# A change to a kernel

A Trainium2 kernel in raw Bass. Each change is traced through the code before it is run; then its result is given, and at the end why.

## The inputs

From the reference program:

~~~python
kernel_name = 'mk_seq_postln_d2_jaxref_r8_0a9ecb'
~~~

The reference program's inputs, by name, type and shape:

~~~text
L0_attn_hidden_states: float32 [8, 1024, 128]
L0_attn_ln_weight: float32 [128]
L0_attn_ln_bias: float32 [128]
L0_attn_k_weight: float32 [512, 128]
L0_attn_q_weight: float32 [512, 128]
L0_attn_bias: float32 [128]
L0_ffn_Wr: float32 [128, 8]
L0_ffn_br: float32 [8]
L0_ffn_W1: float32 [8, 128, 256]
L0_ffn_b1: float32 [8, 256]
L0_ffn_W2: float32 [8, 256, 128]
L0_ffn_b2: float32 [8, 128]
L1_attn_W_in: float32 [128, 512]
L1_attn_conv_w: float32 [256, 1, 4]
L1_attn_conv_b: float32 [256]
L1_attn_A_log: float32 [256, 16]
L1_attn_D: float32 [256]
L1_attn_W_x: float32 [256, 16]
L1_attn_W_dt: float32 [256, 256]
L1_attn_b_dt: float32 [256]
L1_attn_W_out: float32 [256, 128]
L1_ffn_Wg: float32 [128, 8]
L1_ffn_W1: float32 [8, 128, 512]
L1_ffn_W2: float32 [8, 512, 128]
~~~

## The kernel

This version passes the check below. Parts that the changes do not touch are left out, as marked.

~~~python
import math
from contextlib import ExitStack
import concourse.bass as bass
from concourse import mybir
CONSTS = 17
def build_layer_stack(
    nc: bass.Bass,
    x_in, ln_w, ln_b, k_w, q_w, l0_bias,
    wr, br, w1b, b1b, w2b, b2b,
    w_in, conv_w, conv_b, a_log, d_skip, w_x, w_dt, b_dt, w_out,
    wg, w1d, w2d,
    out,
):
# ... lines 14 to 17 left out
    P = 128
    NB, T, H = x_in.shape
    NT = T // P
    CH = 512
    NC_ = T // CH
    TPC = CH // P
    I = k_w.shape[0]
    NI = I // P
    E = wr.shape[1]
    FB = w1b.shape[2]
    NFB = FB // P
    DI = w_in.shape[1] // 2
    ND = DI // P
    NS = a_log.shape[1]
    TAPS = conv_w.shape[2]
# ... lines 33 to 37 left out
    S_MAX = 1.0 - 1e-6
# ... lines 39 to 43 left out
    with ctx:
        def sb(name, shape, dt=fp32):
            return ctx.enter_context(nc.sbuf_tensor(name, shape, dt))
        per, sems = {}, {}
# ... lines 48 to 51 left out
        def need(eng, name, b, k):
            if k or not isinstance(b, int) or b:
                eng.wait_ge(sems[name], b * per[name] + k)
        ident = sb("ident", [P, P])
        identb = sb("identb", [P, P], bf16)
        onesb = sb("onesb", [P, P], bf16)
        before = sb("before", [P, P], bf16)
# ... lines 59 to 66 left out
        knT = sb("knT", [P, I])
        qw = sb("qw", [P, NI, H])
        wr_s = sb("wr_s", [P, E])
# ... lines 70 to 73 left out
        win_s = sb("win_s", [P, 2 * DI])
# ... lines 75 to 78 left out
        wx_s = sb("wx_s", [P, ND, NS])
        wdt_s = sb("wdt_s", [P, ND, DI])
        bdt_s = sb("bdt_s", [P, ND])
# ... lines 82 to 94 left out
        XT1 = sb("XT1", [P, T])
# ... lines 96 to 103 left out
        SC, L1, L2 = of_a(0), of_a(1), of_a(2)
# ... lines 105 to 113 left out
        XS = sb("XS", [P, ND, TAPS - 1 + T])
        YX = XS[:, :, TAPS - 1:]
        ZS = sb("ZS", [P, ND, T])
        XA = sb("XA", [P, ND, T])
        DT = sb("DT", [P, ND, T])
        SP_ = hidden[:, :, :].rearrange("p a t -> p (a t)").rearrange("p (d t) -> p d t", d=ND)
        bsr = sb("bsr", [P, NT, NS])
        bs3 = sb("bs3", [P, NT, 3, NS], bf16)
        bs3T = sb("bs3T", [3 * NS, T], bf16)
# ... lines 123 to 128 left out
        half = sb("half", [P, 1])
# ... lines 130 to 140 left out
        PS = ctx.enter_context(nc.psum_tensor("PS", [P, 8, CH], fp32))
        Z0, GATE, ACC = 0, 2, 3
        YB, SPR = 4, 6
        g3T_ps = PS[:, 3, :].bitcast(bf16)
        bs3T_ps = PS[:, 5, :].bitcast(bf16)
        NJ = NC_ * E * NFB
# ... lines 147 to 157 stand in the diff
            ("x1_done", 1), ("x2_done", 1), ("x3_done", 1), ("x4_done", 1),
# ... lines 159 to 170 stand in the diff
            ("spread_done", NK), ("dA_done", NK), ("scan_done", NK), ("quad_done", NQ), ("y_acc_done", NQ),
            ("yx_done", ND), ("yz_done", ND), ("oC_ps_done", 2), ("yC_done", 1),
            ("x3T_ps_done", 2), ("x3T_done", 2), ("lgD_ps_done", 1), ("mD_done", 1), ("exD_done", 1),
            ("mask_done", 1), ("pos_ps_done", 1), ("put_done", 1), ("get_done", 1),
            ("scattered", 16 * NT), ("slots_loaded", 16), ("xdT_ps_done", 2), ("xdT_done", 2),
            ("g_ps_done", E), ("gelu_done", E), ("yD_ps_done", E), ("yD_done", 2), ("slots_stored", 16),
# ... lines 177 to 185 left out
        N_WEIGHTS = 23 + 2 * E
        W_ALL = 16 * N_WEIGHTS
        block = ctx.enter_context(nc.Block())
# ... lines 189 to 194 stand in the diff
            return ap[:, :].unsqueeze(1).to_broadcast([P, NT, n])
        def flat(ap):
            return ap.rearrange("p a b -> p (a b)")
        def schedule(eng, part):
            def turn(i, has_a, has_b, has_c, has_c1, has_d):
                a, b, c1 = i + 2, i + 1, i + 1
                if has_a:
# ... lines 202 to 228 stand in the diff
                if has_c1:
                    part("c_silu", c1)
# ... lines 231 to 248 stand in the diff
            with eng.Fori(1, NB - 2) as i:
                turn(i, True, True, True, True, True)
            turn(NB - 2, False, True, True, True, True)
            turn(NB - 1, False, False, True, False, True)
            part("mix_and_scan", None, None, None, NB - 1)
        @block.sync
        def _(sp):
            loads = [
# ... lines 257 to 260 left out
                (wr_s[:, :], wr), (w1b_s[:, :, :], w1b.rearrange("e d f -> d e f")),
# ... lines 262 to 276 left out
            for dst, src in loads:
                sp.dma_start(dst, src, allow_slow_non_contiguous=True).then_inc(weights_in, 16)
# ... lines 279 to 282 left out
            def part(what, b, c=None, a=None, d=None):
                if what == "load_x":
                    need(sp, "yA_done", b, 0)
                    sp.dma_start(X[:, :, :],
                                 x_in[bass.ds(b, 1), :, :].rearrange("o (k p) d -> p (o k) d", p=P))\
                        .then_inc(sems["x_loaded"], 16)
                elif what == "d_slots":
                    need(sp, "scattered", b, 16 * NT)
                    sp.dma_start(XD[:, :, :], slot_x.rearrange("(e p) d -> p e d", p=P))\
                        .then_inc(sems["slots_loaded"], 16)
                elif what == "d_ffn":
                    need(sp, "yD_done", b, 2)
                    sp.dma_start(slot_y.rearrange("(e p) d -> p e d", p=P), YD[:, :, :])\
                        .then_inc(sems["slots_stored"], 16)
                elif what == "mix_and_scan" and d is not None:
                    need(sp, "x4_done", d, 1)
                    sp.dma_start(out[bass.ds(d, 1), :, :].rearrange("o (k p) d -> p (o k) d", p=P),
                                 YD[:, :, :]).then_inc(sems["out_stored"], 16)
# ... lines 301 to 303 left out
        def _(pool):
# ... lines 305 to 332 left out
            def affine(a, n):
                if n == 0:
                    need(pool, "xh_done", a, 1)
                    g.tensor_tensor(out=XL[:, :, :], in0=XL[:, :, :], in1=per_token(lnw_bc, H), op=ALU.mult)\
                        .then_inc(sems["pA"], 1)
                elif n == 1:
                    need(pool, "pA", a, 1)
                    g.tensor_tensor(out=XL[:, :, :], in0=XL[:, :, :], in1=per_token(lnb_bc, H), op=ALU.add)\
                        .then_inc(sems["xln_done"], 1)
                else:
                    g.tensor_tensor(out=X[:, :, :], in0=X[:, :, :], in1=per_token(bias_bc, H), op=ALU.add)\
                        .then_inc(sems["pA"], 1)
            def sum_quad(c, q):
                h0 = QUAD * q % N_H
                for r in range(1, QUAD):
                    need(pool, "scan_done", c, QUAD * q + r + 1)
                    if r > 1:
                        need(pool, "pC", c, (QUAD - 2) * q + r - 1)
                    g.tensor_tensor(out=HS[:, h0, :], in0=HS[:, h0, :], in1=HS[:, h0 + r, :], op=ALU.add)\
                        .then_inc(sems["pC" if r < QUAD - 1 else "quad_done"], 1)
            def part(what, b, c=None, a=None, d=None):
                if what == "mix_and_scan":
                    for q in range(LEAD // QUAD, NQ):
                        if c is not None:
                            sum_quad(c, q)
                            if q == NQ // ND + 1:
# ... lines 359 to 375 stand in the diff
                    for t in range(NT):
                        g.indirect_dma_start(
                            out=slot_x, out_offset=bass.IndirectOffsetOnAxis(ap=put_i[:, t:t + 1], axis=0),
                            in_=X3[:, t, :], in_offset=None, bounds_check=SLOTS - 1, oob_is_err=False)\
                            .then_inc(sems["scattered"], 16)
                elif what == "d_ffn":
                    need_apart(pool, "slots_stored", b, 16)
                    need(pool, "get_done", b, 1)
                    for t in range(NT):
                        g.indirect_dma_start(
                            out=XD[:, t, :], out_offset=None, in_=slot_y,
                            in_offset=bass.IndirectOffsetOnAxis(ap=get_i[:, t:t + 1], axis=0))\
                            .then_inc(sems["gathered"], 16)
            schedule(pool, part)
        @block.scalar
        def _(act):
            s = nc.scalar
            LOG_EXP = "natural_log_exp_and_others"
            def inv_root(dst, tmp, src, scale, bias, out_bias, step, b, k):
                s.activation(tmp, src, ACT.Ln, bias=bias, scale=scale).then_inc(sems[step], 1)
# ... lines 396 to 400 left out
            s.activation(nega[:, :, :], nega[:, :, :], ACT.Exp).then_inc(setup_a, 1)
            s.activation(SQ[:, 0:NI, :], kn[:, :, :], ACT.Square).then_inc(setup_a, 1)
            act.wait_ge(setup_v, 3)
            s.activation(ln2[:, 0:NI], n2[:, 0:NI], ACT.Ln, scale=N2_SCALE).then_inc(setup_a, 1)
            act.wait_ge(setup_a, 3)
            s.activation(rn[:, 0:NI], ln2[:, 0:NI], ACT.Exp, bias=rnb[:, 0:1], scale=-0.5).then_inc(setup_a, 1)
            act.wait_ge(setup_pe, 1)
            s.activation(knT[:, :], PS[:, 6, :], ACT.Copy).then_inc(setup_a, 1)
# ... lines 409 to 412 left out
            def copy_turned(dst, bank, b, ps_name, done):
                for c in range(NC_):
                    need(act, ps_name, b, c + 1)
                    s.activation(dst[:, c * CH:(c + 1) * CH], PS[:, bank + c, :], ACT.Copy)\
                        .then_inc(sems[done], 1)
            def decay(c, k):
                d, n_ = k // NS, k % NS
                if n_ == 0:
                    need(act, "dt_done", c, d + 1)
                if k >= N_A:
                    need(act, "scan_done", c, k - N_A + 1)
                s.activation(dA[:, k % N_A, :], DT[:, d, :], ACT.Exp, scale=nega[:, d, n_:n_ + 1])\
                    .then_inc(sems["dA_done"], 1)
            def part(what, b, c=None, a=None, d=None):
                if what == "mix_and_scan":
                    if c is not None:
                        need(act, "dt_done", c, ND)
                    for j in range(NJ):
                        if b is not None:
# ... lines 432 to 434 left out
                                need(act, "hg_done", b, j - 1)
                            s.activation(HR[:, j % 2, :], PS[:, Z0 + j % 2, :], ACT.Relu,
# ... lines 437 to 444 stand in the diff
                            rstd(S1, "A", a, 1, eps_a, 1)
                        if a is not None and j == A_AT + 10:
                            need(act, "xln_done", a, 1)
                            s.activation(SQA, XL[:, :, :], ACT.Square).then_inc(sems["sqA_done"], 1)
                        if a is not None and j == A_AT + 12:
                            need(act, "n2_done", a, 1)
                            inv_root(rn[:, :], ln2[:, :], n2[:, :], N2_SCALE, 0.0, rnb[:, 0:1], "aA", a, 2)\
                                .then_inc(sems["rn_done"], 1)
                    if b is not None:
                        copy_acc(b, 1)
                elif what == "scan_ahead":
                    if c.start == 0:
                        decay(b, 0)
                        decay(b, 1)
                    for k in c:
                        decay(b, k + 2)
                elif what == "log_exp_table":
                    s.preload_act_table_set(LOG_EXP)
# ... lines 463 to 466 left out
                elif what == "a_turn":
                    copy_turned(XT1, 2, b, "qT_ps_done", "qT_done")
                elif what == "a_scores":
                    h = c
                    need(act, "clip_done", b, 2 * (h + 1))
                    s.activation(L1[:, h], SC[:, h], ACT.Ln, bias=1.0)
# ... lines 473 to 497 stand in the diff
                elif what == "b_route":
                    need(act, "mB_done", b, 1)
                    s.activation(S1["w2"][:, :], S1["m2"][:, :], ACT.Exp).then_inc(sems["exB_done"], 1)
                    need(act, "g3T_ps_done", b, 1)
                    s.activation(g3T[:, :], g3T_ps[0:3 * E, :], ACT.Copy).then_inc(sems["g3T_done"], 1)
                elif what == "c_turn":
# ... lines 504 to 518 stand in the diff
                    for d in range(ND):
# ... lines 520 to 538 stand in the diff
                    need(act, "mD_done", b, 1)
                    s.activation(S2["ex"][:, :, :], S2["lg"][:, :, :], ACT.Exp).then_inc(sems["exD_done"], 1)
                elif what == "d_ffn":
                    for h in range(2):
                        need(act, "xdT_ps_done", b, h + 1)
                        s.activation(XDT[:, h * CH:(h + 1) * CH], PS[:, 4 + h, :], ACT.Copy)\
# ... lines 545 to 551 left out
                    for h in range(2):
                        need(act, "yD_ps_done", b, TPC * (h + 1))
                        s.activation(flat(YD[:, TPC * h:TPC * (h + 1), :]), PS[:, 4 + h, :], ACT.Copy)\
                            .then_inc(sems["yD_done"], 1)
            def copy_acc(b, h):
                need(act, "oB_acc_done", b, E * NFB * (h + 1))
                s.activation(OT[:, h, :], PS[:, ACC, :], ACT.Copy).then_inc(sems["oT_done"], 1)
            schedule(act, part)
        @block.vector
        def _(dve):
            v = nc.vector
            count = {}
            def step(ins, name, b):
                count[name] = count.get(name, 0) + 1
                ins.then_inc(sems[name], 1)
                need(dve, name, b, count[name])
# ... lines 568 to 579 left out
            def norm_out(small, dst, src, block_name, b, k, done, chunks=range(NC_)):
# ... lines 581 to 584 left out
                if chunks.stop == NC_:
                    ins.then_inc(sems[done], 1)
            def pick(S, mx, oh, name, b):
                step(v.tensor_reduce(mx[:, :], S["lg"][:, :, :], AX, ALU.max), name, b)
                step(v.tensor_tensor(out=S["t8a"][:, :, :], in0=S["lg"][:, :, :], in1=per_tile(mx), op=ALU.is_equal),
                     name, b)
                step(v.tensor_tensor(out=S["t8b"][:, :, :], in0=S["t8a"][:, :, :], in1=per_token(first, E),
                                     op=ALU.mult), name, b)
                step(v.tensor_reduce(S["ms"][:, :], S["t8b"][:, :, :], AX, ALU.max), name, b)
                step(v.tensor_tensor(out=oh[:, :, :], in0=S["t8b"][:, :, :], in1=per_tile(S["ms"]), op=ALU.is_equal),
                     name, b)
            def split3(dst, rest, src, name, b):
                step(v.tensor_copy(dst[0], src), name, b)
                step(v.tensor_tensor(out=rest, in0=src, in1=dst[0], op=ALU.subtract), name, b)
                step(v.tensor_copy(dst[1], rest), name, b)
                step(v.tensor_tensor(out=rest, in0=rest, in1=dst[1], op=ALU.subtract), name, b)
# ... lines 601 to 607 stand in the diff
            v.tensor_reduce(ms[:, 0:NI], SQ[:, 0:NI, :], AX, ALU.add).then_inc(setup_v, 1)
            dve.wait_ge(setup_v, 2)
            v.tensor_scalar(n2[:, 0:NI], ms[:, 0:NI], 1e-24, None, ALU.max).then_inc(setup_v, 1)
            dve.wait_ge(setup_a, 4)
            for i in range(NI):
                ins = v.tensor_scalar(kn[:, i, :], kn[:, i, :], rn[:, i:i + 1], None, ALU.mult)
# ... lines 614 to 629 left out
            def scan(c, k):
                if k < NK:
                    need(dve, "dA_done", c, k + 1)
                    need(dve, "spread_done", c, k + 1)
                    if k >= N_H:
                        need(dve, "y_acc_done", c, k // QUAD - N_H // QUAD + 1)
                    v.tensor_tensor_scan(HS[:, k % N_H, :], dA[:, k % N_A, :],
                                         flat(PS[:, SPR:SPR + 2, :]), 0.0, ALU.mult, ALU.add)\
                        .then_inc(sems["scan_done"], 1)
                if k == NS + QUAD:
                    skip_and_y(c, 0)
                elif k == NK + QUAD:
                    skip_and_y(c, ND - 1)
                    need(dve, "yx_done", c, ND)
                    v.tensor_tensor(out=YX[:, ND - 1, :], in0=YX[:, ND - 1, :], in1=ZS[:, ND - 1, :],
                                    op=ALU.mult).then_inc(sems["yz_done"], 1)
# ... lines 646 to 659 left out
            def a_norm(a, n):
# ... lines 661 to 666 left out
                elif n == 11:
                    need(dve, "sqA_done", a, 1)
                    step(v.tensor_reduce(ms[:, :], SQA, AX, ALU.add), "vA", a)
                    v.tensor_scalar(n2[:, :], ms[:, :], 1e-24, None, ALU.max).then_inc(sems["n2_done"], 1)
                elif n in (13, 14):
                    need(dve, "rn_done", a, 1)
                    for t in range(TPC * (n - 13), TPC * (n - 12)):
                        ins = v.tensor_scalar(XL[:, t, :], XL[:, t, :], rn[:, t:t + 1], None, ALU.mult)
                    if n == 14:
                        ins.then_inc(sems["qn_done"], 1)
            def part(what, b, c=None, a=None, d=None):
# ... lines 678 to 684 stand in the diff
                            if j >= 2:
                                need(dve, "oB_acc_done", b, j - 1)
                            v.tensor_tensor(out=HG[:, j % 2, :], in0=HR[:, j % 2, :], in1=PS[:, GATE, :],
                                            op=ALU.mult).then_inc(sems["hg_done"], 1)
                        if d is not None and 0 <= j - D_AT < 2 * NC_:
                            d_out(d, j - D_AT)
                        if a is not None and j >= A_AT:
                            a_norm(a, j - A_AT)
                    if d is not None:
                        assert count.pop("vD") == per["vD"]
                elif what == "scan_ahead":
                    for k in c:
                        scan(b, k)
                elif what == "c_norm":
# ... lines 699 to 707 left out
                    assert count.pop("vC") == per["vC"]
                elif what == "b_out":
                    for h in range(NC_):
                        need(dve, "oB_ps_done", b, h + 1)
                        ins = v.tensor_tensor(out=flat(X1[:, TPC * h:TPC * (h + 1), :]), in0=PS[:, h, :],
                                              in1=flat(X1[:, TPC * h:TPC * (h + 1), :]), op=ALU.add)
# ... lines 714 to 716 left out
                    norm_out(S1, X2, X1, "B", b, 1, "x2_done")
                    assert count.pop("vB") == per["vB"]
# ... lines 719 to 739 stand in the diff
                                              AX, ALU.add)
                    step(ins, "vA", b)
# ... lines 742 to 744 left out
                    for t in range(NT):
                        h, r = t // TPC, t % TPC
                        ins = v.scalar_tensor_tensor(out=XL[:, t, :], in0=PS[:, 2 + h, r * P:(r + 1) * P],
                                                     scalar=rn[:, t:t + 1], in1=X[:, t, :],
                                                     op0=ALU.mult, op1=ALU.add)
# ... lines 750 to 755 stand in the diff
                    S, m = S1, "vB"
                    need(dve, "lgB_ps_done", b, 1)
                    step(v.tensor_tensor(out=S["lg"][:, :, :], in0=PS[:, 2, 0:NT * E].rearrange("p (t e) -> p t e", e=E),
                                         in1=per_token(br_bc, E), op=ALU.add), m, b)
                    pick(S, S["m1"], S["oh1"], m, b)
                    step(v.scalar_tensor_tensor(out=S["lg"][:, :, :], in0=S["oh1"][:, :, :], scalar=-3.0e38,
                                                in1=S["lg"][:, :, :], op0=ALU.mult, op1=ALU.add), m, b)
# ... lines 763 to 766 left out
                    step(v.tensor_scalar(S["w1"][:, :], S["w2"][:, :], 1.0, None, ALU.add), m, b)
                    step(v.reciprocal(S["w1"][:, :], S["w1"][:, :]), m, b)
                    step(v.tensor_tensor(out=S["w2"][:, :], in0=S["w2"][:, :], in1=S["w1"][:, :], op=ALU.mult), m, b)
                    v.tensor_tensor(out=S["t8a"][:, :, :], in0=S["oh1"][:, :, :], in1=per_tile(S["w1"]), op=ALU.mult)
                    step(v.tensor_tensor(out=S["t8b"][:, :, :], in0=S["oh2"][:, :, :], in1=per_tile(S["w2"]),
                                         op=ALU.mult), m, b)
                    step(v.tensor_tensor(out=S["t8a"][:, :, :], in0=S["t8a"][:, :, :], in1=S["t8b"][:, :, :],
                                         op=ALU.add), m, b)
                    split3([g3[:, :, i, :] for i in range(3)], S["t8b"][:, :, :], S["t8a"][:, :, :], m, b)\
# ... lines 776 to 782 stand in the diff
                            ins = v.scalar_tensor_tensor(out=XA[:, d, :], in0=XS[:, d, k:k + T],
                                                         scalar=cw_s[:, d, k:k + 1], in1=XA[:, d, :],
                                                         op0=ALU.mult, op1=ALU.add)
                            if k < TAPS - 1:
# ... lines 787 to 805 stand in the diff
                    step(v.tensor_copy(S["lg"][:, :, :], PS[:, 6, 0:NT * E].rearrange("p (t e) -> p t e", e=E)), m, b)
                    pick(S, S["m1"], S["oh1"], m, b)
# ... lines 808 to 810 left out
                    step(v.tensor_tensor(out=S["t8a"][:, :, :], in0=S["oh1"][:, :, :], in1=per_token(base128, E),
                                         op=ALU.mult), m, b)
                    step(v.tensor_reduce(S["slot"][:, :], S["t8a"][:, :, :], AX, ALU.add), m, b)
                elif what == "d_slots":
                    S, m = S2, "vD"
                    need(dve, "pos_ps_done", b, 1)
                    step(v.tensor_tensor(out=S["t8b"][:, :, :], in0=S["oh1"][:, :, :],
# ... lines 818 to 834 left out
        def _(pe):
# ... lines 836 to 843 left out
            def turn(b, src, bank, done, wait_name, wait_k):
                need(pe, wait_name, b, wait_k)
                for t in range(NT):
                    h, r = t // TPC, t % TPC
                    ins = m.transpose(PS[:, bank + h, r * P:(r + 1) * P], src[:, t, :], ident[:, :])
                    if r == TPC - 1:
                        ins.then_inc(sems[done], 1)
            def logits(b, xT, w, bank, xT_done, done):
                need(pe, xT_done, b, 2)
                for t in range(NT):
                    ins = m.matmul(PS[:, bank, t * E:(t + 1) * E], xT[:, t * P:(t + 1) * P], w[:, :],
                                   start=True, stop=True)
                ins.then_inc(sems[done], 1)
# ... lines 857 to 894 left out
            def scan_step(c, k):
                if k >= QUAD + 2 and (k - QUAD - 2) % QUAD == 0 and k - 2 < NK + QUAD:
                    sum_states(c, (k - QUAD - 2) // QUAD)
                if k + 1 < NK:
                    spread(c, k + 1)
                if k == NK + QUAD + 1:
                    need(pe, "yz_done", c, ND)
                    for t in range(NT):
                        h, r = t // TPC, t % TPC
                        for i in range(ND):
                            ins = m.matmul(PS[:, 6 + h, r * P:(r + 1) * P], YX[:, i, t * P:(t + 1) * P],
                                           wout_s[:, i, :], start=(i == 0), stop=(i == ND - 1))
                        if r == TPC - 1:
                            ins.then_inc(sems["oC_ps_done"], 1)
            def part(what, b, c=None, a=None, d=None):
                if what == "mix_and_scan":
                    if b is not None:
# ... lines 912 to 914 left out
                    for j in range(NJ):
                        if b is not None:
                            if j + 1 < NJ:
                                up(b, j + 1)
                            if j:
                                down(b, j - 1)
# ... lines 921 to 927 stand in the diff
                    if c.start == 0:
                        need(pe, "bs3T_done", b, 1)
                        need(pe, "vrel_done", b, 4)
                        spread(b, 0)
                    for k in c:
                        scan_step(b, k)
                elif what == "b_out":
                    for h in range(NC_):
                        need(pe, "oT_done", b, h + 1)
                        for r in range(TPC):
                            ins = m.transpose(PS[:, h, r * P:(r + 1) * P], OT[:, h, r * P:(r + 1) * P],
# ... lines 939 to 955 stand in the diff
                    for h in range(NC_):
                        need(pe, "bpow_done", b, h + 1)
                        for r in range(TPC):
                            for i in range(NI):
                                ins = m.matmul(PS[:, 2 + h, r * P:(r + 1) * P], L1[:, h, i, r * P:(r + 1) * P],
                                               qw[:, i, :], start=(i == 0), stop=(i == NI - 1))
# ... lines 962 to 969 stand in the diff
                                          g3[:, t].rearrange("p a e -> p (a e)"), identb[:, :])
                    ins.then_inc(sems["g3T_ps_done"], 1)
                elif what == "c_turn":
# ... lines 973 to 1012 stand in the diff
                    logits(b, XT2, wg_s, 6, "x3T_done", "lgD_ps_done")
                elif what == "d_slots":
# ... lines 1015 to 1067 left out
~~~

## The check

Each version is built for the chip and then run in the instruction-level simulator with its race detector on. The run must end, and the outputs must be finite and agree with the reference within bounds. A version can fail by a data race, a semaphore race, a deadlock, NaN or inf, wrong values, a read of memory that it has not written, or a refusal by the build. The simulator fills memory that was never written with NaN and refuses most reads of bytes that still belong to an earlier tile.

## Change 1, to the kernel above

~~~diff
--- before.py
+++ after.py
@@ -147,11 +147,13 @@
         NK = ND * NS
         QUAD = 4
         NQ = NK // QUAD
-        LEAD = 8
-        D_AT, A_AT = 1, 6
+        LEAD, EXTRA = 4, 4
+        D_AT, A_AT = 7, 12
+        T2_SCALE = 2.0 / math.pi * (2.0 / math.pi) ** 0.125
+        T2_BIAS = 0.5 * (2.0 / math.pi) ** 0.125
         for name, n in (
             ("x_loaded", 16), ("out_stored", 16),
-            ("vA", 6), ("vB", 22), ("vC", 12), ("vD", 20),
+            ("vA", 7), ("vB", 22), ("vC", 12), ("vD", 20),
             ("aA", 8), ("aB", 1), ("aC", 3), ("aD", 1), ("pA", 2), ("pC", NQ * (QUAD - 2)),
             ("mvA_done", 2), ("mvB_done", 1), ("mvC_done", 1), ("mvD_done", 1),
             ("rstdA_done", 2), ("rstdB_done", 1), ("rstdC_done", 1), ("rstdD_done", 1),
@@ -159,12 +161,12 @@
             ("xh_done", 1), ("xln_done", 1), ("sqA_done", 1),
             ("n2_done", 2), ("rn_done", 2), ("qn_done", 1), ("qT_ps_done", 2), ("qT_done", 2),
             ("s_ps_done", 4), ("clip_done", 4), ("logs_done", 2), ("dlog_done", 2), ("atan_done", 2),
-            ("t4_done", 2), ("bpow_done", 2), ("xo_ps_done", 2), ("sqX_done", 2), ("yA_done", 1),
+            ("t4_done", 1), ("bpow_done", 2), ("xo_ps_done", 2), ("sqX_done", 2), ("yA_done", 1),
             ("x1T_ps_done", 2), ("x1T_done", 2), ("lgB_ps_done", 1), ("mB_done", 1), ("exB_done", 1),
             ("g3_done", 1), ("g3T_ps_done", 1), ("g3T_done", 1),
             ("z_ps_done", NJ), ("relu_done", NJ), ("gate_ps_done", 2 * E),
             ("hg_done", NJ), ("oB_acc_done", NJ), ("oT_done", 2), ("oB_ps_done", 2), ("yB_done", 1),
-            ("x2T_ps_done", 2), ("x2T_done", 2), ("xz_ps_done", 8), ("xs_done", 4), ("zs_done", 4),
+            ("x2T_ps_done", 2), ("x2T_done", 2), ("xs_ps_done", 4), ("z_in_ps_done", 4), ("xs_done", 4), ("zs_done", 4),
             ("silz_done", 1), ("conv_done", ND), ("xa_done", ND),
             ("dt_ps_done", 4), ("abs_done", 4), ("vrel_done", 4), ("sp_done", ND), ("dt_done", ND),
             ("bs_ps_done", 1), ("bs3_done", 1), ("bs3T_ps_done", 1), ("bs3T_done", 1),
@@ -189,6 +191,9 @@
         def need_apart(eng, name, b, k):
             eng.wait_ge(consts_done, CONSTS)
             need(eng, name, b, k)
+        def scans_beside(j):
+            before_j, after_j = (LEAD + n + min(n // 2, EXTRA) for n in (j, j + 1))
+            return range(before_j, after_j)
         def per_tile(ap):
             return ap[:, :].unsqueeze(2).to_broadcast([P, NT, E])
         def per_token(ap, n):
@@ -202,27 +207,30 @@
                     part("load_x", a)
                 part("mix_and_scan", b if has_b else None, i if has_c else None, a if has_a else None,
                      i - 1 if not isinstance(i, int) or i >= 1 else None)
+                if has_a:
+                    part("a_turn", a)
                 if has_c:
                     part("c_norm", i)
                 if has_b:
                     part("b_out", b)
-                if has_a:
-                    part("a_turn", a)
                 if has_d:
                     part("d_turn", i)
                 if has_a:
                     part("a_scores", a, 0)
-                if has_d:
-                    part("d_route", i)
                 if has_c1:
                     part("c_turn", c1)
                 if has_d:
+                    part("d_route", i)
+                if has_a:
+                    part("a_scores", a, 1)
+                if has_d:
                     part("d_slots", i)
                 if has_a:
-                    part("a_scores", a, 1)
+                    part("a_atanh", a, 0)
                 if has_c1:
                     part("c_in", c1)
                 if has_a:
+                    part("a_atanh", a, 1)
                     part("a_angle", a)
                 if has_d:
                     part("d_ffn", i)
@@ -231,18 +239,23 @@
                 if has_a:
                     part("a_mix", a)
                 part("log_exp_table", None)
+                if has_a:
+                    part("a_out", a, 0)
                 if has_c1:
-                    part("c_delta", c1)
+                    part("c_delta", c1, 0)
                 if has_a:
-                    part("a_out", a)
+                    part("a_out", a, 1)
+                    part("b_turn", a)
+                if has_c1:
+                    part("c_delta", c1, 1)
+                if has_a:
+                    part("b_logits", a)
                 if has_c1:
                     part("scan_ahead", c1, range(0, LEAD // 2))
                 if has_a:
-                    part("b_turn", a)
+                    part("b_route", a)
                 if has_c1:
                     part("scan_ahead", c1, range(LEAD // 2, LEAD))
-                if has_a:
-                    part("b_route", a)
             turn(-2, True, False, False, False, False)
             turn(-1, True, True, False, True, False)
             turn(0, True, True, True, True, True)
@@ -359,17 +372,17 @@
                                 need(pool, "yx_done", c, 1)
                                 g.tensor_tensor(out=YX[:, 0, :], in0=YX[:, 0, :], in1=ZS[:, 0, :], op=ALU.mult)\
                                     .then_inc(sems["yz_done"], 1)
-                        if a is not None and 0 <= q - LEAD // QUAD - 1 < 3:
-                            affine(a, q - LEAD // QUAD - 1)
-                elif what == "scan_ahead":
-                    for q in range(c.start // QUAD, c.stop // QUAD):
+                        if a is not None and q >= NQ - 3:
+                            affine(a, q - NQ + 3)
+                elif what == "scan_ahead" and c.stop == LEAD:
+                    for q in range(0, LEAD // QUAD):
                         sum_quad(b, q)
                 elif what == "c_delta":
-                    for d in range(ND):
-                        need(pool, "sp_done", b, d + 1)
-                        need(pool, "vrel_done", b, NC_ * (d + 1))
-                        g.tensor_tensor(out=DT[:, d, :], in0=DT[:, d, :], in1=SP_[:, d, :], op=ALU.add)\
-                            .then_inc(sems["dt_done"], 1)
+                    d = c
+                    need(pool, "sp_done", b, d + 1)
+                    need(pool, "vrel_done", b, NC_ * (d + 1))
+                    g.tensor_tensor(out=DT[:, d, :], in0=DT[:, d, :], in1=SP_[:, d, :], op=ALU.add)\
+                        .then_inc(sems["dt_done"], 1)
                 elif what == "d_slots":
                     need(pool, "put_done", b, 1)
                     g.tensor_tensor(out=held_p[:, :], in0=bias_bc[:, 0:1], in1=bias_bc[:, 0:1], op=ALU.add)
@@ -437,8 +450,10 @@
                                          bias=b1_s[:, e, f:f + 1]).then_inc(sems["relu_done"], 1)
                             if j == E * NFB + 1:
                                 copy_acc(b, 0)
-                        if c is not None and j + LEAD + 2 < NK:
-                            decay(c, j + LEAD + 2)
+                        if c is not None:
+                            for k in scans_beside(j):
+                                if k + 2 < NK:
+                                    decay(c, k + 2)
                         if d is not None and j == D_AT + 1:
                             rstd(S2, "D", d, 1, eps_l, 1)
                         if a is not None and j == A_AT + 1:
@@ -473,25 +488,27 @@
                     s.activation(L2[:, h], SC[:, h], ACT.Ln, bias=1.0, scale=-1.0)\
                         .then_inc(sems["logs_done"], 1)
                 elif what == "a_angle":
+                    s.preload_act_table_set("sigmoid_and_others")
                     for h in range(NC_):
                         need(act, "dlog_done", b, h + 1)
                         s.activation(L2[:, h], L1[:, h], ACT.Tanh, scale=0.25).then_inc(sems["aA"], 1)
                         need(act, "aA", b, 3 + 2 * h)
                         s.activation(SC[:, h], L2[:, h], ACT.Arctan).then_inc(sems["atan_done"], 1)
                         need(act, "atan_done", b, h + 1)
-                        s.activation(L1[:, h], SC[:, h], ACT.Square, bias=half[:, 0:1], scale=2.0 / math.pi)\
+                        s.activation(L1[:, h], SC[:, h], ACT.Square, bias=half[:, 0:1], scale=T2_SCALE)\
                             .then_inc(sems["aA"], 1)
-                        need(act, "aA", b, 4 + 2 * h)
-                        s.activation(L2[:, h], L1[:, h], ACT.Square).then_inc(sems["t4_done"], 1)
-                elif what == "a_mix":
+                        if h == 0:
+                            need(act, "aA", b, 4)
+                            s.activation(L2[:, h], L1[:, h], ACT.Square).then_inc(sems["t4_done"], 1)
+                elif what == "a_out" and c == 0:
                     for h in range(NC_):
                         need(act, "xo_ps_done", b, h + 1)
                         s.activation(flat(SQ[:, TPC * h:TPC * (h + 1), :]), PS[:, 2 + h, :], ACT.Square)\
                             .then_inc(sems["sqX_done"], 1)
-                elif what == "a_out":
                     need(act, "n2_done", b, 2)
                     inv_root(rn[:, :], ln2[:, :], n2[:, :], N2_SCALE, 0.0, rnb[:, 0:1], "aA", b, 7)\
                         .then_inc(sems["rn_done"], 1)
+                elif what == "a_out":
                     rstd(S1, "A", b, 2, eps_l, 8)
                 elif what == "b_turn":
                     copy_turned(XT1, 0, b, "x1T_ps_done", "x1T_done")
@@ -504,15 +521,10 @@
                     need(act, "lgD_ps_done", b, 0)
                     copy_turned(XT2, 4, b, "x2T_ps_done", "x2T_done")
                 elif what == "c_in":
-                    k = 0
-                    for h in range(NC_):
-                        for d in range(2 * ND):
-                            need(act, "xz_ps_done", b, k + 1)
-                            dst = (XS[:, d, TAPS - 1 + h * CH:TAPS - 1 + (h + 1) * CH] if d < ND
-                                   else ZS[:, d - ND, h * CH:(h + 1) * CH])
-                            s.activation(dst, PS[:, 4 + k % 4, :], ACT.Copy)\
-                                .then_inc(sems["xs_done" if d < ND else "zs_done"], 1)
-                            k += 1
+                    for k in range(2 * NC_):
+                        need(act, "z_in_ps_done", b, k + 1)
+                        s.activation(ZS[:, k // NC_, k % NC_ * CH:(k % NC_ + 1) * CH], PS[:, 4 + k, :], ACT.Copy)\
+                            .then_inc(sems["zs_done"], 1)
                 elif what == "c_silu":
                     need(act, "zs_done", b, 4)
                     s.activation(ZS[:, :, :], ZS[:, :, :], ACT.Silu).then_inc(sems["silz_done"], 1)
@@ -520,19 +532,19 @@
                         need(act, "conv_done", b, d + 1)
                         s.activation(XA[:, d, :], XA[:, d, :], ACT.Silu).then_inc(sems["xa_done"], 1)
                 elif what == "c_delta":
-                    k = 0
-                    for d in range(ND):
-                        for h in range(NC_):
-                            need(act, "dt_ps_done", b, k + 1)
-                            s.activation(SP_[:, d, h * CH:(h + 1) * CH], PS[:, 4 + k, :], ACT.Abs,
-                                         bias=bdt_s[:, d:d + 1]).then_inc(sems["abs_done"], 1)
-                            k += 1
-                        need(act, "abs_done", b, k)
-                        s.activation(SP_[:, d, :], SP_[:, d, :], ACT.Exp, scale=-1.0).then_inc(sems["aC"], 1)
-                        need(act, "aC", b, d + 1)
-                        s.activation(SP_[:, d, :], SP_[:, d, :], ACT.Ln, bias=1.0).then_inc(sems["sp_done"], 1)
-                    need(act, "bs3T_ps_done", b, 1)
-                    s.activation(bs3T[:, :], bs3T_ps[0:3 * NS, :], ACT.Copy).then_inc(sems["bs3T_done"], 1)
+                    d = c
+                    for h in range(NC_):
+                        k = NC_ * d + h
+                        need(act, "dt_ps_done", b, k + 1)
+                        s.activation(SP_[:, d, h * CH:(h + 1) * CH], PS[:, 4 + k, :], ACT.Abs,
+                                     bias=bdt_s[:, d:d + 1]).then_inc(sems["abs_done"], 1)
+                    need(act, "abs_done", b, NC_ * (d + 1))
+                    s.activation(SP_[:, d, :], SP_[:, d, :], ACT.Exp, scale=-1.0).then_inc(sems["aC"], 1)
+                    need(act, "aC", b, d + 1)
+                    s.activation(SP_[:, d, :], SP_[:, d, :], ACT.Ln, bias=1.0).then_inc(sems["sp_done"], 1)
+                    if d == ND - 1:
+                        need(act, "bs3T_ps_done", b, 1)
+                        s.activation(bs3T[:, :], bs3T_ps[0:3 * NS, :], ACT.Copy).then_inc(sems["bs3T_done"], 1)
                 elif what == "d_turn":
                     copy_turned(XT2, 4, b, "x3T_ps_done", "x3T_done")
                 elif what == "d_route":
@@ -601,7 +613,7 @@
                 return v.tensor_copy(dst[2], rest)
             v.memset(eps_a[:, :], 1e-12)
             v.memset(eps_l[:, :], 1e-5)
-            v.memset(half[:, :], 0.5)
+            v.memset(half[:, :], T2_BIAS)
             v.memset(rnb[:, :], RN_BIAS).then_inc(setup_v, 1)
             dve.wait_ge(setup_a, 2)
             v.tensor_scalar(nega[:, :, :], nega[:, :, :], -1.0, None, ALU.mult)
@@ -678,7 +690,8 @@
                 if what == "mix_and_scan":
                     for j in range(NJ):
                         if c is not None:
-                            scan(c, j + LEAD)
+                            for k in scans_beside(j):
+                                scan(c, k)
                         if b is not None:
                             need(dve, "gate_ps_done", b, j // NFB + 1)
                             need(dve, "relu_done", b, j + 1)
@@ -719,21 +732,26 @@
                 elif what == "a_scores":
                     h = c
                     for u in (2 * h, 2 * h + 1):
-                        i2 = 2 * (u % 2)
+                        i2, bank = 2 * (u % 2), 2 - 2 * (u % 2)
                         need(dve, "s_ps_done", b, u + 1)
-                        v.tensor_scalar(SC[:, h, i2:i2 + 2, :], PS[:, i2:i2 + 2, :], S_MAX, -S_MAX,
+                        v.tensor_scalar(SC[:, h, i2:i2 + 2, :], PS[:, bank:bank + 2, :], S_MAX, -S_MAX,
                                         ALU.min, ALU.max).then_inc(sems["clip_done"], 1)
+                elif what == "a_atanh":
+                    h = c
                     need(dve, "logs_done", b, h + 1)
                     v.tensor_tensor(out=L1[:, h], in0=L1[:, h], in1=L2[:, h], op=ALU.subtract)\
                         .then_inc(sems["dlog_done"], 1)
                 elif what == "a_mix":
                     for h in range(NC_):
-                        need(dve, "t4_done", b, h + 1)
-                        v.tensor_scalar(SC[:, h], SC[:, h], 2.0 / math.pi, 0.5, ALU.mult, ALU.add)
+                        if h == 0:
+                            need(dve, "t4_done", b, 1)
+                        else:
+                            need(dve, "aA", b, 6)
+                            step(v.tensor_tensor(out=L2[:, h], in0=L1[:, h], in1=L1[:, h], op=ALU.mult), "vA", b)
                         step(v.tensor_tensor(out=L2[:, h], in0=L2[:, h], in1=L2[:, h], op=ALU.mult), "vA", b)
-                        v.tensor_tensor(out=L1[:, h], in0=L2[:, h], in1=SC[:, h], op=ALU.mult)\
-                            .then_inc(sems["bpow_done"], 1)
-                elif what == "a_out":
+                        v.scalar_tensor_tensor(out=L1[:, h], in0=SC[:, h], scalar=math.pi / 4, in1=L2[:, h],
+                                               op0=ALU.add, op1=ALU.mult).then_inc(sems["bpow_done"], 1)
+                elif what == "a_out" and c == 0:
                     for h in range(NC_):
                         need(dve, "sqX_done", b, h + 1)
                         ins = v.tensor_reduce(ms[:, TPC * h:TPC * (h + 1)], SQ[:, TPC * h:TPC * (h + 1), :],
@@ -750,6 +768,7 @@
                     ins.then_inc(sems["yA_done"], 1)
                     need(dve, "yA_done", b, 1)
                     norm_in(S1, XL, "A", b)
+                elif what == "a_out":
                     norm_out(S1, X1, XL, "A", b, 2, "x1_done")
                     assert count.pop("vA") == per["vA"]
                 elif what == "b_route":
@@ -776,7 +795,11 @@
                         .then_inc(sems["g3_done"], 1)
                 elif what == "c_in":
                     for d in range(ND):
-                        need(dve, "xs_done", b, 2 * ND)
+                        for h in range(NC_):
+                            need(dve, "xs_ps_done", b, NC_ * d + h + 1)
+                            step(v.tensor_copy(XS[:, d, TAPS - 1 + h * CH:TAPS - 1 + (h + 1) * CH],
+                                               PS[:, 4 + NC_ * d + h, :]), "xs_done", b)
+                    for d in range(ND):
                         step(v.tensor_scalar(XA[:, d, :], XS[:, d, 0:T], cw_s[:, d, 0:1], cb_s[:, d:d + 1],
                                              ALU.mult, ALU.add), "vC", b)
                         for k in range(1, TAPS):
@@ -787,19 +810,20 @@
                                 step(ins, "vC", b)
                             else:
                                 ins.then_inc(sems["conv_done"], 1)
+                    count.pop("xs_done")
                 elif what == "c_delta":
-                    k = 0
-                    for d in range(ND):
-                        for h in range(NC_):
-                            need(dve, "abs_done", b, k + 1)
-                            v.tensor_scalar(DT[:, d, h * CH:(h + 1) * CH], PS[:, 4 + k, :], bdt_s[:, d:d + 1],
-                                            0.0, ALU.add, ALU.max).then_inc(sems["vrel_done"], 1)
-                            k += 1
-                    need(dve, "bs_ps_done", b, 1)
-                    step(v.tensor_copy(bsr[:, :, :], PS[:, 4, 0:NT * NS].rearrange("p (t n) -> p t n", n=NS)),
-                         "vC", b)
-                    split3([bs3[:, :, i, :] for i in range(3)], bsr[:, :, :], bsr[:, :, :], "vC", b)\
-                        .then_inc(sems["bs3_done"], 1)
+                    d = c
+                    for h in range(NC_):
+                        k = NC_ * d + h
+                        need(dve, "abs_done", b, k + 1)
+                        v.tensor_scalar(DT[:, d, h * CH:(h + 1) * CH], PS[:, 4 + k, :], bdt_s[:, d:d + 1],
+                                        0.0, ALU.add, ALU.max).then_inc(sems["vrel_done"], 1)
+                    if d == ND - 1:
+                        need(dve, "bs_ps_done", b, 1)
+                        step(v.tensor_copy(bsr[:, :, :],
+                                           PS[:, 4, 0:NT * NS].rearrange("p (t n) -> p t n", n=NS)), "vC", b)
+                        split3([bs3[:, :, i, :] for i in range(3)], bsr[:, :, :], bsr[:, :, :], "vC", b)\
+                            .then_inc(sems["bs3_done"], 1)
                 elif what == "d_route":
                     S, m = S2, "vD"
                     need(dve, "lgD_ps_done", b, 1)
@@ -921,7 +945,8 @@
                                 if j % NFB == 0:
                                     gate(b, j)
                         if c is not None:
-                            scan_step(c, j + LEAD)
+                            for k in scans_beside(j):
+                                scan_step(c, k)
                     if b is not None:
                         down(b, NJ - 1)
                 elif what == "scan_ahead":
@@ -939,17 +964,18 @@
                                               ident[:, :])
                         ins.then_inc(sems["oB_ps_done"], 1)
                 elif what == "a_turn":
+                    need(pe, "oT_done", b, 0)
                     turn(b, XL, 2, "qT_ps_done", "qn_done", 1)
                 elif what == "a_scores":
                     h = c
                     need(pe, "yB_done", b, 0)
                     for u in (2 * h, 2 * h + 1):
-                        i2 = 2 * (u % 2)
+                        i2, bank = 2 * (u % 2), 2 - 2 * (u % 2)
                         need(pe, "qT_done", b, 2)
                         if u >= 2:
                             need(pe, "clip_done", b, u - 1)
                         for i in range(i2, i2 + 2):
-                            ins = m.matmul(PS[:, i, :], knT[:, i * P:(i + 1) * P], XT1[:, h * CH:(h + 1) * CH],
+                            ins = m.matmul(PS[:, bank + i - i2, :], knT[:, i * P:(i + 1) * P], XT1[:, h * CH:(h + 1) * CH],
                                            start=True, stop=True)
                         ins.then_inc(sems["s_ps_done"], 1)
                 elif what == "a_mix":
@@ -962,8 +988,9 @@
                         ins.then_inc(sems["xo_ps_done"], 1)
                 elif what == "b_turn":
                     turn(b, X1, 0, "x1T_ps_done", "x1_done", 1)
+                elif what == "b_logits":
+                    logits(b, XT1, wr_s, 2, "x1T_done", "lgB_ps_done")
                 elif what == "b_route":
-                    logits(b, XT1, wr_s, 2, "x1T_done", "lgB_ps_done")
                     need(pe, "g3_done", b, 1)
                     for t in range(NT):
                         ins = m.transpose(g3T_ps[0:3 * E, t * P:(t + 1) * P],
@@ -973,40 +1000,38 @@
                     turn(b, X2, 4, "x2T_ps_done", "x2_done", 1)
                 elif what == "c_in":
                     need(pe, "put_done", b, 0)
-                    k = 0
-                    for h in range(NC_):
-                        need(pe, "x2T_done", b, 2)
-                        for d in range(2 * ND):
-                            if k >= 4:
-                                need(pe, "xs_done" if d < ND else "zs_done", b, k % 2 + 1)
-                            m.matmul(PS[:, 4 + k % 4, :], win_s[:, d * P:(d + 1) * P],
+                    need(pe, "x2T_done", b, 2)
+                    for what_in, first_d, done in (("xs", 0, "xs_ps_done"), ("z", ND, "z_in_ps_done")):
+                        for k in range(ND * NC_):
+                            if what_in == "z":
+                                need(pe, "xs_done", b, k + 1)
+                            d, h = first_d + k // NC_, k % NC_
+                            m.matmul(PS[:, 4 + k, :], win_s[:, d * P:(d + 1) * P],
                                      XT2[:, h * CH:(h + 1) * CH], start=True, stop=True)\
-                                .then_inc(sems["xz_ps_done"], 1)
-                            k += 1
-                    need(pe, "xs_done", b, 4)
+                                .then_inc(sems[done], 1)
                     need(pe, "zs_done", b, 4)
                 elif what == "c_delta":
+                    d = c
+                    if d == 0:
+                        need(pe, "yD_done", b, 0)
                     need(pe, "xa_done", b, ND)
-                    need(pe, "yD_done", b, 0)
-                    k = 0
-                    for d in range(ND):
-                        for h in range(NC_):
+                    for h in range(NC_):
+                        for i in range(ND):
+                            ins = m.matmul(PS[:, 4 + NC_ * d + h, :], wdt_s[:, i, d * P:(d + 1) * P],
+                                           XA[:, i, h * CH:(h + 1) * CH], start=(i == 0), stop=(i == ND - 1))
+                        ins.then_inc(sems["dt_ps_done"], 1)
+                    if d == ND - 1:
+                        need(pe, "vrel_done", b, 2)
+                        for t in range(NT):
                             for i in range(ND):
-                                ins = m.matmul(PS[:, 4 + k, :], wdt_s[:, i, d * P:(d + 1) * P],
-                                               XA[:, i, h * CH:(h + 1) * CH], start=(i == 0), stop=(i == ND - 1))
-                            ins.then_inc(sems["dt_ps_done"], 1)
-                            k += 1
-                    need(pe, "vrel_done", b, 2)
-                    for t in range(NT):
-                        for i in range(ND):
-                            ins = m.matmul(PS[:, 4, t * NS:(t + 1) * NS], XA[:, i, t * P:(t + 1) * P],
-                                           wx_s[:, i, :], start=(i == 0), stop=(i == ND - 1))
-                    ins.then_inc(sems["bs_ps_done"], 1)
-                    need_apart(pe, "bs3_done", b, 1)
-                    for t in range(NT):
-                        ins = m.transpose(bs3T_ps[0:3 * NS, t * P:(t + 1) * P],
-                                          bs3[:, t].rearrange("p a n -> p (a n)"), identb[:, :])
-                    ins.then_inc(sems["bs3T_ps_done"], 1)
+                                ins = m.matmul(PS[:, 4, t * NS:(t + 1) * NS], XA[:, i, t * P:(t + 1) * P],
+                                               wx_s[:, i, :], start=(i == 0), stop=(i == ND - 1))
+                        ins.then_inc(sems["bs_ps_done"], 1)
+                        need_apart(pe, "bs3_done", b, 1)
+                        for t in range(NT):
+                            ins = m.transpose(bs3T_ps[0:3 * NS, t * P:(t + 1) * P],
+                                              bs3[:, t].rearrange("p a n -> p (a n)"), identb[:, :])
+                        ins.then_inc(sems["bs3T_ps_done"], 1)
                 elif what == "d_turn":
                     turn(b, X3, 4, "x3T_ps_done", "x3_done", 1)
                 elif what == "d_route":
~~~

### Trace

**Step 1. Hunks in order.**
- Constants: LEAD 8→4, EXTRA=4, D_AT 7, A_AT 12, T2_SCALE, T2_BIAS. `vA` per block is 7, `t4_done` 1. `xz_ps_done` becomes `xs_ps_done` and `z_in_ps_done`.
- `scans_beside` is new.
- `schedule`: `a_turn` now precedes `c_norm`. `c_turn` now precedes `d_route`. `a_atanh`, `b_logits` and split `c_delta`/`a_out` are new.
- Pool: affine stages at q ≥ NQ-3, `sum_quad` ahead for quad 0 only, `c_delta` per d.
- Scalar: decays through `scans_beside`, angle scaling, `sqX` moved to `a_out` 0, `c_in` copies only z, `c_delta` per d.
- Vector: `half` value, scans, bank swap in the clip, `a_atanh`, `a_mix` formula, xs copies, `c_delta` per d.
- PE: `scan_step` loop, `oT_done` wait in `a_turn`, score banks swapped, `b_logits`, `c_in` order, `c_delta` per d.

**Step 2. Scan ranges.** NC_=2, and the waits fit E=8, NFB=2, so NJ=32. NK is taken as 32, NQ as 8 (ND=2 from the 4 `dt_ps_done`). `scans_beside(0)` = range(4,5), (1) = range(5,7), (2) = range(7,8), (10) = range(18,19), (31) = range(39,40). The ranges are contiguous from 4 to 39, the old top. `NK + QUAD + 1` = 37 is reached. `scan_ahead` covers 0–1 and 2–3 and issues decays 0–5; the mix starts with decay 6. No index is skipped or repeated.

**Step 3. Does a two-scan trip deadlock?** At j=1 the Vector engine runs scans 5 and 6 before its multiply. Scan 6 needs `spread(6)`, made by `scan_step(5)` at PE j=1. Before that PE runs `up(2)` and `down(0)`, which ask for no Vector work later than trip 0. Scans therefore do not wait on a later multiply. Closed, within the printed lines.

**Step 4. Pool affine.** q=5,6,7 give n=0,1,2. `sum_quad(6)` needs `scan_done` 28, which is scan 27 at j=19; Scalar asks for `xln_done` at j=22 and Vector for `sqA_done` at j=23. `xh_done` is raised in left-out lines of `a_norm`. Affine 1 waits on `pA` 1, and affine 2 raises `pA` to 2, its per-block count.

**Step 5. `a_turn` earlier, banks 2 and 3.** Bank 3 is ACC, still read by `copy_acc(b, 1)`. The new `need(pe, "oT_done", b, 0)` with b=a waits for 2a increments, which covers block a-1, the one just mixed. That copy follows `oB_acc_done`, which follows the multiplies that read GATE bank 2. The new line closes both banks.

**Step 6. Score banks.** u=0 writes banks 2–3 after `qT_done` 2, so the turned copy has been read. u=1 writes banks 0–1 after `need(pe, "yB_done", b, 0)`, so the preceding block's `b_out` reads are over. u=2 waits for `clip_done` 1 and u=3 for 2, each the earlier user of its pair. The clip reads `PS[:, bank:bank + 2, :]` with the same bank. Correct.

**Step 7. `c_turn` before `d_route`.** Both the x3 and x2 transposes use banks 4–5 and XT2.
- XT2: Scalar's `c_turn` has `need(act, "lgD_ps_done", b, 0)` with b=i+1, so all logits through block i are finished before XT2 is overwritten. PE issues `d_route` without waiting for that copy, so there is no cycle either.
- PSUM: the PE queue in turn 0 is now `turn(0, X3, 4, "x3T_ps_done", "x3_done", 1)`, then `a_scores(2, 0)`, then `turn(1, X2, 4, "x2T_ps_done", "x2_done", 1)`. Scalar reads banks 4–5 in `copy_turned(XT2, 4, b, "x3T_ps_done", "x3T_done")`. What makes the second PE turn wait for that read?

**Step 8. Following the waits.** In the passing order, `d_route` came first, and `logits` opens with `need(pe, xT_done, b, 2)`, that is `x3T_done` 2. That wait protected banks 4–5 for the following `c_turn`. It now sits after `c_turn` on PE.
- `turn` waits only for `x2_done`. Its increment comes from Vector's `b_out`, placed before `d_turn`; `norm_out` may depend on Scalar's `rstd` for B, but Scalar reaches that before its x3T copy.
- `a_scores(…, 0)` on PE waits for `yB_done` (Vector) and `qT_done` 2, which Scalar raises in `a_turn`, earlier than `d_turn`. For u=0 and 1 there is no `clip_done` wait.
- The printed `d_turn` and `c_turn` branches of PE each hold only the `turn` call.

No chain leads from `x3T_done` to the second turn. The score matmuls between them give time but no ordering. PE's transposes into banks 4 and 5 are unordered with Scalar's reads of the same bytes, and the Trainium skill's PSUM page says that two engines on one bank and quadrant must be guarded by semaphore because the hardware does not arbitrate. This recurs in each turn with both d and c1, first in turn 0.

**Step 9. `c_in`.** xs occupies banks 4–7. Each Vector copy raises `xs_done`, and z matmul k waits for `xs_done` k+1 before reusing bank 4+k. Scalar copies z bank 4+k after `z_in_ps_done` k+1. `count.pop("xs_done")` resets the per-block count of 4. Vector reads of PSUM into fp32 SBUF are legal.

**Step 10. Angle arithmetic.** With c=(2/π)^(1/8), Square gives c²t², and two more squarings give c⁸t⁸=(2/π)t⁸. Times (x+π/4), this is t⁹, as before. Scalar's `aA` numbers are 3,4,5,6, so `need(dve, "aA", b, 6)` is the h=1 square. One extra `vA` step matches 7.

**Step 11. Split `c_delta` and `a_out`.** d=0 uses banks 4–5 and d=1 uses 6–7; bank 4 is reused for bs after `vrel_done` 2. `b_turn` uses banks 0–1, and `b_logits` bank 2 after `x1T_done`. `sqX_done` is still raised before Vector's reduce. No cycle shows.

**Step 12. Weighing.** The one fault found is the missing order between Scalar's x3T copy from banks 4–5 and PE's x2 transposes into them. It is present on every schedule as an unordered pair, although timing may keep the values right. The forecast is that the race detector reports it in turn 0.

Verdict before the run: it fails with a data race (chance of passing: 8 in 100).

### Result

The version failed with a data race.

~~~text
PsumBankConflict: PSUM bank conflict (core 0): PE WRITE(PS) and the earlier Activation READ(PS) both use PSUM bank 4, partitions 0-31, and nothing orders them: the earlier instruction is Activation instruction #193 and engine PE is only synchronized with Activation instructions through #192.
Prior Instruction I-1293 : ACT Activation wait:S[x3T_ps_done]>=1 out=[dt.float32@XT2_set:[[1024, 128], [1, 512]]] in=[dt.float32@PS_set+2048:[[4096, 128], [1, 512]], 0, 1, 0] func=ActivationFunctionType.Copy  update:S[x3T_done]++1
Current Instruction I-5844 :  PE Matmult wait:S[x2_done]>=2 out=[dt.float32@PS_set+2048:[[4096, 128], [1, 128]]] in=[dt.float32@ident_set:[[128, 128], [1, 128]], dt.float32@X2_set:[[1024, 128], [1, 128]]] start_tensor_calc=True stop_tensor_calc=True is_transpose=True tile_size=(128, 128) tile_position=(0, 0) 
~~~

## Trying a fix

Steps 7 and 8 found this. The current PE write to `PS_set+2048` is block 1's first x2 transpose; its only wait is `x2_done`>=2. The prior read is ACT #193, the x3T copy of bank 4, while PE is synchronized only through #192. PE's `c_turn` needs a wait on `x3T_done`.

~~~diff
--- before.py
+++ after.py
@@ -998,4 +998,5 @@
                     ins.then_inc(sems["g3T_ps_done"], 1)
                 elif what == "c_turn":
+                    need(pe, "x3T_done", b, 0)
                     turn(b, X2, 4, "x2T_ps_done", "x2_done", 1)
                 elif what == "c_in":
~~~

For b=i+1 the wait asks for 2(i+1) increments: both x3T copies of every block through i, so banks 4 and 5 are free. For block 0 it emits nothing, as there is no earlier copy. Scalar's `d_turn` needs only the x3 transposes, which PE issues earlier, so no cycle arises, and no count changes. The main risk is a second fault in the large reordering, especially where left-out lines share buffers. Chance of passing: 80 in 100.

The patched version passed the check.

The run confirms that the added wait removes the unordered pair and that no second fault shows; the patched version was not run on a chip. The patch cures the fault and keeps the new order of parts. The wait is coarser than one bank: the bank-4 transposes now wait for the bank-5 copy as well. In a turn that has both parts, the later `need(pe, xT_done, b, 2)` in `logits` for block i asks for a count already reached; in the last turn, which has no `c_turn`, it is still the wait for the copies.

## Why change 1 failed

The rule comes from the Trainium skill's PSUM page: two engines on one bank and quadrant must be ordered by semaphore. Before the change `d_route` stood ahead of `c_turn`, so the wait in `logits` protected the banks. A chip is exposed too: overlap raises `PSUM_COLLISION` and can give the read wrong data, and a write that lands before the read replaces X3's transpose. Whether the score matmuls delay PE enough was not run.

The trace in hindsight. The forecast was right. Steps 7 and 8 decided it: they named the banks, the Scalar copy, the second PE turn, turn 0 and the displaced `x3T_done` wait. The message bears out bank 4, the copy and the turn, and the patched version bears out the missing wait. Recounted: the scan ranges run from 4 to 39, `sum_quad(6)` needs `scan_done` 28, and `aA` goes 3, 4, 5, 6. Step 2 took NK as 32 and NFB as 2 without working them out from the printed shapes; step 4 left `xh_done` to omitted lines. The patched version keeps the new scan ranges, score banks, `c_in` order, angle scaling and split `c_delta`, so in the simulator those doubts are settled. The trace named no second fault, and the run showed none.

To carry over. When schedule parts that share PSUM banks are swapped, list the waits each moved part carried for its neighbours: a consumer's wait on a copy may be the only thing that orders the next writer of those banks.
